# A change to a kernel

A Trainium2 kernel in raw Bass. Each change is traced through the code before it is run; then its result is given, and at the end why.

## The inputs

From the reference program:

~~~python
kernel_name = 'mk_hybrid_d1_jaxref_r8_1a0be8'
~~~

The reference program's inputs, by name, type and shape:

~~~text
L0_attn_a_x: float32 [8, 512, 128]
L0_attn_a_w_qkv: float32 [384, 128]
L0_attn_a_w_gated: float32 [128, 128]
L0_attn_a_w_proj: float32 [128, 128]
L0_attn_a_gn_weight: float32 [128]
L0_attn_a_gn_bias: float32 [128]
L0_attn_b_log_dt: float32 [128, 1]
L0_attn_b_log_A_real: float32 [128, 16]
L0_attn_b_A_imag: float32 [128, 16]
L0_attn_b_B: float32 [128, 16, 2]
L0_attn_b_C: float32 [128, 16, 2]
L0_attn_b_D: float32 [128]
L0_ffn_router_w: float32 [128, 4]
L0_ffn_router_b: float32 [4]
L0_ffn_w1: float32 [4, 128, 512]
L0_ffn_w3: float32 [4, 128, 512]
L0_ffn_w2: float32 [4, 512, 128]
~~~

## The kernel

This version passes the check below. Parts that the changes do not touch are left out, as marked.

~~~python
from contextlib import ExitStack
import numpy as np
import concourse.bass as bass
from concourse import mybir
F32 = mybir.dt.float32
F32R = mybir.dt.float32r
ALU = mybir.AluOpType
ACT = mybir.ActivationFunctionType
AX_X = mybir.AxisListType.X
P = 128
B, T, C = 8, 512, 128
NC = T // P
H, HD = 16, 8
HG = 4
E, F = 4, 512
FC = F // P
NCH = E * FC
NS = 16
EPS = 1e-5
PER_TURN = (28, 54, 38)
BEHIND = 3
LATE, PARTS = 16 * 5, 16 * 6
# ... lines 23 to 48 left out
    def __init__(self, eng, sem):
        self.eng, self.sem, self.base, self.k, self.loops = eng, sem, 0, 0, 0
    def did(self, ins):
        ins.then_inc(self.sem, 1)
        self.k += 1
    def link(self, ins):
        self.did(ins)
        self.wait()
    def wait(self, back=0):
        self.eng.wait_ge(self.sem, self.base + self.k - back)
def steps(eng, own, first, step, last):
    first()
    if own is None:
        with eng.Fori(0, (B - 2) // 2) as j:
            step(2 * j + 1, 1)
            step(2 * j + 2, 0)
    else:
        k0, per = own.k, PER_TURN[own.loops]
        with eng.Fori(0, (B - 2) // 2) as j:
            own.base, own.k = k0 + j * per, 0
            step(2 * j + 1, 1)
            step(2 * j + 2, 0)
            assert own.k == per, own.k
        own.base, own.k = 0, k0 + (B - 2) // 2 * per
        own.loops += 1
    last()
def build(nc, x, w5, wv, wp, gn, log_dt, log_a, a_im, bc, cc, dd, rw, rb, w1, w3, w2,
          rope, causal, same_head, head_mean, onehot, ident, lower, out):
    ctx = ExitStack()
    with ctx:
        def sem(name):
            return ctx.enter_context(nc.semaphore(name))
        def alloc(stack, name, shape, dt=F32):
            return stack.enter_context(nc.sbuf_tensor(name, shape, dt))
        bank = [ctx.enter_context(nc.psum_tensor(f"bank{i}", [P, 512], F32)) for i in range(8)]
        gate_rows = nc.dram_tensor("gate_rows", (2, 2, P * NC * E), F32, kind="Internal").ap()
        X = alloc(ctx, "X", [P, B, NC, C])
        W1 = [alloc(ctx, f"W1{s}", [P, E, F], F32R) for s in ("hi", "lo")]
        W3 = [alloc(ctx, f"W3{s}", [P, E, F], F32R) for s in ("hi", "lo")]
        ID = alloc(ctx, "ID", [P, P])
# ... lines 89 to 95 left out
        RW = alloc(ctx, "RW", [P, P])
        RB = alloc(ctx, "RB", [P, 1, E])
        LG = alloc(ctx, "LG", [P, NC, E])
        LD = alloc(ctx, "LD", [P, NC, E])
        LE = alloc(ctx, "LE", [P, NC, E])
        mx = alloc(ctx, "mx", [P, NC])
        GT = alloc(ctx, "GT", [P, NC, E, E])
        EQ = alloc(ctx, "EQ", [P, NC, E, E])
        LOWER = alloc(ctx, "LOWER", [P, NC, E, E])
# ... lines 105 to 107 left out
        G = alloc(ctx, "G", [P, NC, E])
        EULER = alloc(ctx, "EULER", [P, NS])
        xs = [[alloc(ctx, f"x{s}0", [P, T], F32R) for s in ("hi", "lo")]]
        GB = [alloc(ctx, "GB0", [P, T, E])]
        att = ExitStack()
        with att:
            QE = [alloc(att, f"QE{i}", [P, H, T]) for i in range(2)]
# ... lines 115 to 117 left out
            RP = alloc(att, "RP", [P, 4, T])
            CAUS = alloc(att, "CAUS", [P, HG, P])
            SAME = alloc(att, "SAME", [P, P])
            HMEAN = alloc(att, "HMEAN", [P, P])
            ONEHOT = alloc(att, "ONEHOT", [P, H])
            GN = alloc(att, "GN", [P, 2])
# ... lines 124 to 126 left out
            V = [alloc(att, f"V{i}", [P, NC, C]) for i in range(2)]
            VE = [alloc(att, f"VE{i}", [P, NC, HG, C]) for i in range(2)]
            PR = alloc(att, "PR", [P, 8, HG, P])
            t1 = alloc(att, "t1", [P, T])
            t2 = alloc(att, "t2", [P, T])
            SG = [alloc(att, f"SG{i}", [P, T]) for i in range(2)]
# ... lines 133 to 145 left out
        DD = alloc(ctx, "DD", [P, 1])
        DT = alloc(ctx, "DT", [P, 1])
        L2 = alloc(ctx, "L2", [P, B, 2, NS])
        tmp = alloc(ctx, "tmp", [P, B, 2, NS])
        K = alloc(ctx, "K", [P, B])
# ... lines 151 to 157 left out
        XT = alloc(ctx, "XT", [P, B, T])
        DK = alloc(ctx, "DK", [P, B, P])
# ... lines 160 to 166 left out
        half_set, zero_set, ve_zero, euler_set = (
            sem("half_set"), sem("zero_set"), sem("ve_zero"), sem("euler_set"))
        w_hi, w_lo = ([sem(f"w_{s}{i}") for i in range(3)] for s in ("hi", "lo"))
        dve_own, pool_own = sem("dve_own"), sem("pool_own")
        a_ve, a_rs, a_xn = sem("a_variance"), sem("a_rstd"), sem("a_normed")
        KINDS = {"T": 1, "q": 1, "k": 1, "v": 1, "kt": 1, "gn": 0, "proj": 0, "qs": 0, "ks": 0, "g": 0}
# ... lines 173 to 177 left out
        sc_ready, sc_copied, p_dve, p_pool, pv_done = (
            sem("sc_ready"), sem("sc_copied"), sem("p_dve"), sem("p_pool"), sem("pv_done"))
        st_ready, st_sb, y_sb = sem("st_ready"), sem("st_sb"), sem("y_sb")
        gm_ready, gv_ready, gr_ready, og_ready, x1_done = (
            sem("gm_ready"), sem("gv_ready"), sem("gr_ready"), sem("og_ready"), sem("x1_done"))
# ... lines 183 to 189 left out
        def read_of(kind, m):
            return {"T": (xnT_ready, m + 1), "v": (v_ready, 5 * m + 5), "kt": (ktok_ready, m + 1),
                    "q": (rope_done, 4 * m + 1), "qs": (rope_done, 4 * m + 2),
                    "k": (rope_done, 4 * m + 3), "ks": (rope_done, 4 * m + 4),
                    "g": (sg_ready, m + 1), "gn": (gn_read, m + 1), "proj": (x1_done, m + 1)}[kind]
# ... lines 195 to 209 left out
        def ready_for(eng, kind, m):
            eng.wait_ge(made[kind], m + 1)
            return bank[6 + KINDS[kind]]
        def wait_apart(eng, semaphore, value):
            if not isinstance(value, int):
                value = eng.to_reg(value)
                eng.wait_ge(x_first, 16)
            eng.wait_ge(semaphore, value)
        def batch(m):
            return X[:, m:m + 1] if isinstance(m, int) else X[:, bass.ds(m, 1)]
        def tiles(m):
            return [batch(m)[:, 0, c, :] for c in range(NC)]
        def beside(k, *parts):
            for part in parts:
                if k in part:
                    part[k]()
        def begun(i, n):
            return not (isinstance(i, int) and i < n)
# ... lines 228 to 253 left out
            def gates_out(g, p):
                sp.wait_ge(mix["gates"], g + 1)
                row = gate_rows[0, p]
                sp.dma_start(row.rearrange("(c q e) -> q c e", c=NC, e=E), G[:])\
                    .then_inc(mix["gst"], 16)
                sp.wait_ge(mix["gst"], 16 * (g + 1))
                sp.dma_start(GB[p][:].rearrange("q t e -> q (t e)"),
                             row.partition_broadcast(P)).then_inc(mix["gld"], 16)
            def s4d_parts():
                sp.wait_ge(sc_ready, 16 * B)
                parts = ((DT[:], log_dt), (rows[:, 0], log_a), (rows[:, 1], a_im),
                         (BC4[:, 0:2], bc), (BC4[:, 2:4], cc),
                         (DD[:], dd.rearrange("(h o) -> h o", o=1)))
                for dst, src in parts:
                    sp.dma_start(dst, src).then_inc(par_in, 16)
                assert 16 * len(parts) == PARTS
# ... lines 270 to 281 left out
        def _(pe):
            def front_T(m, p):
                pe.wait_ge(a_xn, m + 1)
                ps = free_for(pe, "T", m)
                for c in range(NC):
                    mm = pe.transpose(ps[:, c * P:(c + 1) * P], xn[:, c, :], ID[:])
                mm.then_inc(made["T"], 1)
            def project(kind, i, m, p):
                ps = free_for(pe, kind, m)
                pe.wait_ge(xnT_ready, m + 1)
                pe.matmul(ps[:], Wq5[:, i, :], xnT[:], start=True, stop=True).then_inc(made[kind], 1)
            def project_v(m, p):
                ps = free_for(pe, "v", m)
                for c in range(NC):
                    mm = pe.matmul(ps[:, c * P:(c + 1) * P], xnT[:, c * P:(c + 1) * P], Wv[:],
                                   start=True, stop=True)
                mm.then_inc(made["v"], 1)
            def front_kt(m, p):
                ps = free_for(pe, "kt", m)
                pe.wait_ge(qk_ready, 2 * m + 2)
                for c in range(NC):
                    mm = pe.transpose(ps[:, c * P:(c + 1) * P], kT[p][:, c * P:(c + 1) * P], ID[:])
                mm.then_inc(made["kt"], 1)
# ... lines 305 to 321 left out
            def state(n, p, c):
                pe.wait_ge(ktok_ready, n + 1)
                if begun(3 * n + c, 1):
                    pe.wait_ge(st_sb, 3 * n + c)
                pe.matmul(bank[5][:, 0:C], ktok[p][:, c, :], V[p][:, c, :], start=(c == 0),
                          stop=(c == 2), skip_group_check=True).then_inc(st_ready, 1)
            def mix_v(n, p, c):
                cs = slice(c * P, (c + 1) * P)
                if c == 0 and begun(n, 1):
                    pe.wait_ge(y_sb, n)
                if c:
                    pe.wait_ge(st_sb, 3 * n + c)
                    pe.matmul(bank[4][:, cs], STsb[:, c, :], qT[p][:, cs], start=True, stop=False,
                              skip_group_check=True)
                pe.wait_ge(p_dve, 12 * n + 3 * c + 3)
                pe.wait_ge(p_pool, 4 * n + c + 1)
                for i in range(HG):
                    for hg in range(HG):
                        mm = pe.matmul(bank[4][32 * hg:32 * hg + 32, cs],
                                       VE[p][:, c, i, 32 * hg:32 * hg + 32],
                                       PR[:, (4 * c + hg) % 8, i, :],
                                       start=(c == 0 and i == 0), stop=(i == HG - 1),
                                       skip_group_check=True)
                mm.then_inc(pv_done, 1)
            def group_mean(m):
                pe.wait_ge(gm_ready, m + 1)
                ps = free_for(pe, "gn", m)
                pe.matmul(ps[:, 0:2], HMEAN[:], gmv[:], start=True, stop=True).then_inc(made["gn"], 1)
            def project_out(m):
                pe.wait_ge(og_ready, m + 1)
                ps = free_for(pe, "proj", m)
                for c in range(NC):
                    mm = pe.matmul(ps[:, c * P:(c + 1) * P], og[:, c * P:(c + 1) * P], Wp[:],
                                   start=True, stop=True)
                mm.then_inc(made["proj"], 1)
            def step(n, p, extra={}, front=True, tail=True):
                q = 1 - p
                for s in range(16):
                    scores(n, p, s)
                    if s in (4, 7, 10):
                        state(n, p, s // 3 - 1)
                    if s == 1 and tail:
                        mix_v(n - 1, q, 3)
                    if s == 4 and tail:
                        group_mean(n - 1)
                    if s == 5:
                        if front:
                            front_T(n + 1, q)
                        mix_v(n, p, 0)
                    if s == 8 and tail:
                        project_out(n - 1)
                    if s == 9:
                        mix_v(n, p, 1)
                    if s == 13:
                        mix_v(n, p, 2)
                    if front:
                        for at, kind, i in ((7, "q", 0), (9, "qs", 1), (10, "k", 2), (11, "ks", 3),
                                            (13, "g", 4)):
                            if s == at:
                                project(kind, i, n + 1, q)
                        if s == 12:
                            project_v(n + 1, q)
                        if s == 14:
                            front_kt(n + 1, q)
                    beside(s, extra)
            def tile_T(g):
                pe.wait_ge(mix["xn"], g + 1)
                if begun(g, 1):
                    pe.wait_ge(mix["lr"], g)
                for c in range(NC):
                    mm = pe.transpose(bank[7][:, c * P:(c + 1) * P], xn[:, c, :], ID[:])
                mm.then_inc(mix["T"], 1)
            def logits(g):
                pe.wait_ge(mix["xT"], g + 1)
                pe.wait_ge(mix["hx"], g + 1)
                for c in range(NC):
                    mm = pe.matmul(bank[7][:, c * P:(c + 1) * P], xnT[:, c * P:(c + 1) * P],
                                   RW[:], start=True, stop=True)
                mm.then_inc(mix["lg"], 1)
            def split_product(ps, w, cols, v, start, stop):
                for a, (i, j) in enumerate(((0, 0), (0, 1), (1, 0))):
                    mm = pe.matmul(ps[:], w[i][cols], v[j][:], start=(start and a == 0),
                                   stop=(stop and a == 2))
                return mm
            def up(g, p, k):
                e, m = divmod(k, FC)
                cols = (slice(None), e, slice(m * P, (m + 1) * P))
                i = NCH * g + k
                if begun(i, 2):
                    pe.wait_ge(mix["sa"], i - 1)
                split_product(bank[k % 2], W1, cols, xs[p], True, True).then_inc(mix["a"], 1)
                if begun(i, 2):
                    pe.wait_ge(mix["h"], i - 1)
                split_product(bank[2 + k % 2], W3, cols, xs[p], True, True).then_inc(mix["b"], 1)
            def down(g, k):
                e, m = divmod(k, FC)
                if m == 0 and begun(4 * g + e, 2):
                    pe.wait_ge(mix["og"], 4 * g + e - 1)
                pe.wait_ge(mix["lo"], NCH * g + k + 1)
                mm = split_product(bank[4 + e % 2], W2, (slice(None), k, slice(None)), hs[k % 4],
                                   m == 0, m == FC - 1)
                if m == FC - 1:
                    mm.then_inc(mix["o"], 1)
            def tile_back(g):
                pe.wait_ge(mix["os"], g + 1)
                for c in range(NC):
                    mm = pe.transpose(bank[6][:, c * P:(c + 1) * P],
                                      oacc[:, c * P:(c + 1) * P], ID[:])
                mm.then_inc(mix["ob"], 1)
            def turn(b):
                pe.wait_ge(s_xn, b + 1)
                pe.wait_ge(mix["lr"], b + 3)
                for c in range(NC):
                    mm = pe.transpose(bank[7][:, c * P:(c + 1) * P], xns[:, c, :], ID[:])
                mm.then_inc(s_T, 1)
            def convolve(b):
                pe.wait_ge(s_xT, b + 1)
                pe.wait_ge(dk_ready, b + 1)
                pe.wait_ge(mix["xd"], B - 2 if b < 2 else B - 1 if b < B - 2 else B)
                if b:
                    pe.wait_ge(x3_done, b)
                for c in range(NC):
                    cs = slice(c * P, (c + 1) * P)
                    for l in range(b + 1):
                        mm = pe.matmul(bank[6][:, cs], XT[:, b - l, cs], DK[:, l, :],
                                       start=(l == 0), stop=(l == b))
                mm.then_inc(s_y, 1)
            def front_at(g, later=0):
                return {7 + later: lambda: tile_T(g), 10 + later: lambda: logits(g)}
            def tail_at(g):
                return {0: lambda: down(g, NCH - 3), 1: lambda: down(g, NCH - 2),
                        2: lambda: down(g, NCH - 1), 5: lambda: tile_back(g)}
            def turn_at(b):
                return {14: lambda: turn(b)}
            def mixture_step(g, p, *others):
                pe.wait_ge(mix["lx"], g + 1)
                for k in range(NCH):
                    up(g, p, k)
                    if k >= BEHIND:
                        down(g, k - BEHIND)
                    beside(k, *others)
            def first_step(n, p):
                mixture_step(n, p, tail_at(n - 1), front_at(n + 1), turn_at(n - 1))
            def second_step(n, p):
                mixture_step(B + n, p, tail_at(B + n - 1), front_at(B + n + 1),
                             {4: lambda: pe.wait_ge(x3_done, B)})
            pe.wait_ge(att_in, 32)
            front_T(0, 0)
            for kind, i in (("q", 0), ("qs", 1), ("k", 2), ("ks", 3)):
                project(kind, i, 0, 0)
            pe.wait_ge(rope_in, 48)
            project_v(0, 0)
            project("g", 4, 0, 0)
            front_kt(0, 0)
            pe.wait_ge(ve_zero, 2)
            pe.wait_ge(v_ready, 5)
            pe.wait_ge(late_in, LATE)
            pe.wait_ge(zero_set, 5)
            steps(pe, None, lambda: step(0, 0, tail=False), step, lambda: step(
                B - 1, 1, {5: lambda: tile_T(0), 9: lambda: logits(0)}, front=False))
            pe.wait_ge(p_dve, 3 * NC * B)
            pe.wait_ge(w_lo[0], 1)
            pe.wait_ge(w_lo[1], 1)
            steps(pe, None, lambda: mixture_step(0, 0, front_at(1), {
                0: lambda: mix_v(B - 1, 1, 3), 2: lambda: (
                    group_mean(B - 1), pe.wait_ge(w_lo[2], 1), pe.wait_ge(y_sb, B)),
                6: lambda: project_out(B - 1)}), first_step,
                lambda: mixture_step(B - 1, 1, {
                    1: lambda: convolve(0), 3: lambda: convolve(1),
                    5: lambda: pe.wait_ge(x3_done, 2), 8: lambda: convolve(2),
                    10: lambda: convolve(3), 12: lambda: convolve(4), 14: lambda: convolve(5)},
                    tail_at(B - 2), front_at(B, 1), turn_at(B - 2)))
            steps(pe, None, lambda: mixture_step(B, 0, tail_at(B - 1), front_at(B + 1), {
                10: lambda: convolve(B - 2), 14: lambda: turn(B - 1),
                15: lambda: convolve(B - 1)}), second_step,
                lambda: mixture_step(2 * B - 1, 1, tail_at(2 * B - 2)))
            for k in (0, 1, 2, 5):
                tail_at(2 * B - 1)[k]()
        @block.scalar
        def _(act):
            def spread(m, p, k):
                hg, i = divmod(k, 3)
                h = 4 * hg + (0, 2, 3)[i]
                if k == 0:
                    act.wait_ge(qk_ready, 2 * m + 1)
                nc.scalar.activation(QE[p][:, h, :], qT[p][:], ACT.Copy,
                                     scale=ONEHOT[:, h:h + 1]).then_inc(qe_act, 1)
            def copy_T(m):
                ps = ready_for(act, "T", m)
                nc.scalar.activation(xnT[:], ps[:], ACT.Copy).then_inc(xnT_ready, 1)
            def copy_v(m, p):
                ps = ready_for(act, "v", m)
                nc.scalar.activation(V[p][:].rearrange("p c h -> p (c h)"), ps[:], ACT.Copy)\
                    .then_inc(v_ready, 1)
                pv = ps[:].rearrange("p (c g i d) -> p c g i d", c=NC, g=HG, i=HG)
                vv = VE[p][:].rearrange("p c i (g j d) -> p c i g j d", g=HG, j=HG)
                for i in range(HG):
                    nc.scalar.activation(vv[:, :, i, :, i, :], pv[:, :, :, i, :], ACT.Copy)\
                        .then_inc(v_ready, 1)
            def gate(m, p):
                ps = ready_for(act, "g", m)
                nc.scalar.activation(SG[p][:], ps[:], ACT.Silu).then_inc(sg_ready, 1)
            def copy_kt(m, p):
                ps = ready_for(act, "kt", m)
                nc.scalar.activation(ktok[p][:].rearrange("p c h -> p (c h)"), ps[:], ACT.Copy)\
                    .then_inc(ktok_ready, 1)
            def copy_scores(n, c):
                k = 4 * n + c
                if begun(k, 2):
                    act.wait_ge(pv_done, k - 1)
                act.wait_ge(sc_ready, 16 * n + 4 * c + 4)
                nc.scalar.activation(PR[:, (4 * c + 3) % 8].rearrange("p i t -> p (i t)"), bank[3][:],
                                     ACT.Copy).then_inc(sc_copied, 1)
            def read_y(m):
                act.wait_ge(pv_done, 4 * m + 4)
                nc.scalar.activation(Ysb[:], bank[4][:], ACT.Copy).then_inc(y_sb, 1)
            def step(n, p, extra={}, front=True, tail=True):
                q = 1 - p
                if tail:
                    read_y(n - 1)
                copy_scores(n, 0)
                if front:
                    copy_T(n + 1)
                beside(0, extra)
                copy_scores(n, 1)
                beside(1, extra)
                if front:
                    for k in range(3):
                        spread(n + 1, q, k)
                copy_scores(n, 2)
                beside(2, extra)
                if front:
                    for k in range(3, 6):
                        spread(n + 1, q, k)
                    copy_v(n + 1, q)
                    gate(n + 1, q)
                copy_scores(n, 3)
                if front:
                    for k in range(6, 12):
                        spread(n + 1, q, k)
                    copy_kt(n + 1, q)
            def first():
                copy_T(0)
                for k in range(12):
                    spread(0, 0, k)
                    if k == 2:
                        copy_v(0, 0)
                        gate(0, 0)
                        copy_kt(0, 0)
                step(0, 0, tail=False)
            def high(i, dst, raw):
                act.wait_ge(w_in[i], 16)
                nc.scalar.activation(dst[0][:], raw, ACT.Copy).then_inc(w_hi[i], 1)
            def mixture_front(g, p):
                act.wait_ge(mix["T"], g + 1)
                if begun(g, 1):
                    act.wait_ge(mix["lx"], g)
                    act.wait_ge(mix["lg"], g)
                nc.scalar.activation(xnT[:], bank[7][:], ACT.Copy).then_inc(mix["xT"], 1)
                if begun(g, 2):
                    act.wait_ge(mix["b"], NCH * (g - 1))
                nc.scalar.activation(xs[p][0][:], bank[7][:], ACT.Copy).then_inc(mix["hx"], 1)
            def hidden_high(g, k):
                act.wait_ge(mix["h"], NCH * g + k + 1)
                nc.scalar.activation(hs[k % 4][0][:], hf[k % 2][:], ACT.Copy)\
                    .then_inc(mix["hi"], 1)
            def turned(b):
                act.wait_ge(s_T, b + 1)
                dst = XT[:, b, :] if isinstance(b, int) else (
                    XT[:, bass.ds(b, 1), :].rearrange("p o t -> p (o t)"))
                nc.scalar.activation(dst, bank[7][:], ACT.Copy).then_inc(s_xT, 1)
            def diagonal(l):
                act.wait_ge(k_ready, 1)
                nc.scalar.activation(DK[:, l, :], ID[:], ACT.Copy, scale=K[:, l:l + 1])\
                    .then_inc(dk_ready, 1)
            def front_at(g, p, later=0):
                return {8 + later: lambda: mixture_front(g, p)}
            def tail_at(g):
                return {0: lambda: hidden_high(g, NCH - 1)}
            def turn_at(b):
                return {15: lambda: turned(b)}
            def mixture_step(g, p, *others):
                for k in range(NCH):
                    i = NCH * g + k
                    act.wait_ge(mix["a"], i + 1)
                    if begun(i, 2):
                        act.wait_ge(mix["h"], i - 1)
                    nc.scalar.activation(sa[k % 2][:], bank[k % 2][:], ACT.Silu)\
                        .then_inc(mix["sa"], 1)
                    if k:
                        hidden_high(g, k - 1)
                    beside(k, *others)
            def first_step(n, p):
                mixture_step(n, p, tail_at(n - 1), front_at(n + 1, 1 - p), turn_at(n - 1))
            def second_step(n, p):
                mixture_step(B + n, p, tail_at(B + n - 1), front_at(B + n + 1, 1 - p))
            act.wait_ge(rope_in, 48)
            act.wait_ge(ve_zero, 2)
            steps(act, None, first, step, lambda: step(B - 1, 1, {
                0: lambda: high(0, W1, W1raw), 1: lambda: (high(1, W3, W3raw), mixture_front(0, 0)),
                2: lambda: high(2, W2, W2raw)}, front=False))
            read_y(B - 1)
            steps(act, None, lambda: mixture_step(0, 0, front_at(1, 1)), first_step,
                  lambda: mixture_step(B - 1, 1, tail_at(B - 2), front_at(B, 0, 1), turn_at(B - 2),
                                       {k: lambda k=k: diagonal(k) for k in range(B)}))
            steps(act, None, lambda: mixture_step(B, 0, tail_at(B - 1), front_at(B + 1, 1), {
                15: lambda: turned(B - 1)}), second_step,
                lambda: mixture_step(2 * B - 1, 1, tail_at(2 * B - 2)))
            tail_at(2 * B - 1)[0]()
        @block.vector
        def _(dve):
            own = Own(dve, dve_own)
            tt, ts, stt = nc.vector.tensor_tensor, nc.vector.tensor_scalar, nc.vector.scalar_tensor_tensor
            def norm_stats(src, st, mv_, ve, ready):
                for c in range(NC):
                    own.did(nc.vector.bn_stats(st[:, c, :], src[c]))
                wait_apart(dve, dve_own, own.base + own.k)
                for c in range(NC):
                    own.did(nc.vector.bn_aggr(mv_[:, c, :], st[:, c, :]))
                own.wait()
                ts(ve, mv_[:, :, 1], EPS, None, ALU.add).then_inc(ready, 1)
            def norm_apply(dst, src, mv_, rs, done):
                for c in range(NC):
                    a = ts(dst[:, c, :], src[c], mv_[:, c, 0:1], rs[:, c:c + 1],
                           ALU.subtract, ALU.mult)
                a.then_inc(done, 1)
            def a_stats(m):
                if isinstance(m, int):
                    dve.wait_ge(*[(x_first, 16), (x_second, 16)][m])
                norm_stats(tiles(m), stats, mv, veps[:], a_ve)
            def a_apply(m):
                dve.wait_ge(a_rs, m + 1)
                if begun(m, 1):
                    dve.wait_ge(made["T"], m)
                norm_apply(xn, tiles(m), mv, rstd, a_xn)
            def rope_half(m, p, kind, i, dst):
                ps = ready_for(dve, kind, m)
                if kind == "q" and begun(m, 2):
                    dve.wait_ge(og_ready, m - 1)
                if kind == "k":
                    dve.wait_ge(qk_ready, 2 * m + 1)
                tt(dst[:], ps[:], RP[:, i, :], ALU.mult).then_inc(rope_done, 1)
            def rope_add(m, dst, i):
                dve.wait_ge(rope_done, 4 * m + 2 * i + 2)
                tt(dst[:], t1[:], t2[:], ALU.add).then_inc(qk_ready, 1)
            def mask(n, p, s):
                c, hg = divmod(s, HG)
                if hg == 3:
                    return
                if hg == 0 and begun(4 * n + c, 2):
                    dve.wait_ge(pv_done, 4 * n + c - 1)
                dve.wait_ge(sc_ready, 16 * n + s + 1)
                tt(PR[:, s % 8], bank[hg][:].rearrange("p (i t) -> p i t", i=HG), CAUS[:],
                   ALU.mult).then_inc(p_dve, 1)
            def state(n, p, c):
                dve.wait_ge(st_ready, 3 * n + c)
                if begun(n, 1):
                    dve.wait_ge(pv_done, 4 * (n - 1) + c + 1)
                tt(STsb[:, c, :], bank[5][:, 0:C], SAME[:], ALU.mult).then_inc(st_sb, 1)
            def group_a(m):
                dve.wait_ge(y_sb, m + 1)
                own.did(nc.vector.bn_stats(gs6[:], Ysb[:]))
                wait_apart(dve, dve_own, own.base + own.k)
                own.link(nc.vector.bn_aggr(gmv[:], gs6[:]))
                stt(out=gmv[:, 1:2], in0=gmv[:, 0:1], scalar=gmv[:, 0:1], in1=gmv[:, 1:2],
                    op0=ALU.mult, op1=ALU.add).then_inc(gm_ready, 1)
            def group_b(m):
                ps = ready_for(dve, "gn", m)
                nc.vector.tensor_copy(gst[:], ps[:, 0:2]).then_inc(gn_read, 1)
                dve.wait_ge(gn_read, m + 1)
                own.link(stt(out=gsm[:, 0:1], in0=gst[:, 0:1], scalar=gst[:, 0:1], in1=gst[:, 1:2],
                             op0=ALU.mult, op1=ALU.subtract))
                ts(gsm[:, 1:2], gsm[:, 0:1], -1.0, EPS, ALU.mult, ALU.add).then_inc(gv_ready, 1)
            def group_c(m, p):
                dve.wait_ge(gr_ready, m + 1)
                own.link(tt(gsm[:, 3:4], gsm[:, 2:3], GN[:, 0:1], ALU.mult))
                own.link(stt(out=gsm[:, 4:5], in0=gst[:, 0:1], scalar=gsm[:, 3:4], in1=GN[:, 1:2],
                             op0=ALU.mult, op1=ALU.subtract))
                dve.wait_ge(sg_ready, m + 1)
                own.link(ts(t1[:], Ysb[:], gsm[:, 3:4], gsm[:, 4:5], ALU.mult, ALU.subtract))
                tt(og[:], t1[:], SG[p][:], ALU.mult).then_inc(og_ready, 1)
            def add_to_x(m, ps, done):
                xb = batch(m).rearrange("p o c h -> p (o c h)")
                tt(xb, ps[:], xb, ALU.add).then_inc(done, 1)
            def residual(m):
                add_to_x(m, ready_for(dve, "proj", m), x1_done)
            def step(n, p, extra={}, front=True, tail=True):
                q = 1 - p
                for s in range(16):
                    mask(n, p, s)
                    if s == 0 and front:
                        a_stats(n + 1)
                    if s in (5, 8, 11):
                        state(n, p, s // 3)
                    if s == 2 and tail:
                        group_a(n - 1)
                    if s == 3 and front:
                        a_apply(n + 1)
                    if s == 5 and tail:
                        group_b(n - 1)
                    if s == 6 and tail:
                        group_c(n - 1, q)
                    if s == 8 and tail:
                        residual(n - 1)
                    if front:
                        if s == 7:
                            rope_half(n + 1, q, "q", 0, t1)
                        if s == 9:
                            rope_half(n + 1, q, "qs", 1, t2)
                            rope_add(n + 1, qT[q], 0)
                        if s == 10:
                            rope_half(n + 1, q, "k", 2, t1)
                        if s == 11:
                            rope_half(n + 1, q, "ks", 3, t2)
                            rope_add(n + 1, kT[q], 1)
                    beside(s, extra)
            def first():
                a_stats(0)
                a_apply(0)
                dve.wait_ge(rope_in, 48)
                rope_half(0, 0, "q", 0, t1)
                rope_half(0, 0, "qs", 1, t2)
                rope_add(0, qT[0], 0)
                rope_half(0, 0, "k", 2, t1)
                rope_half(0, 0, "ks", 3, t2)
                rope_add(0, kT[0], 1)
                dve.wait_ge(late_in, LATE)
                step(0, 0, tail=False)
                dve.wait_ge(x_rest, 16 * (B - 2))
            def low_part(i, dst, raw):
                dve.wait_ge(w_hi[i], 1)
                tt(dst[1][:], raw, dst[0][:].bitcast(F32), ALU.subtract).then_inc(w_lo[i], 1)
            def m_stats(g, b):
                norm_stats(tiles(b), stats, mv, veps[:], mix["ve"])
            def m_normed(g, b):
                dve.wait_ge(mix["rs"], g + 1)
                if begun(g, 1):
                    dve.wait_ge(mix["T"], g)
                norm_apply(xn, tiles(b), mv, rstd, mix["xn"])
            def s_normed(b):
                dve.wait_ge(s_rs, b + 1)
                dve.wait_ge(mix["T"], b + 3)
                norm_apply(xns, tiles(b), smv, srs, s_xn)
            def low_x(g, p):
                dve.wait_ge(mix["hx"], g + 1)
                tt(xs[p][1][:], xnT[:], xs[p][0][:].bitcast(F32), ALU.subtract)\
                    .then_inc(mix["lx"], 1)
            def route_a(g):
                dve.wait_ge(mix["lg"], g + 1)
                tt(LG[:], bank[7][:].rearrange("p (c e) -> p c e", c=NC)[:, :, 0:E],
                   RB[:].to_broadcast([P, NC, E]), ALU.add).then_inc(mix["lr"], 1)
            def route_b(g):
                dve.wait_ge(mix["lr"], g + 1)
                own.did(nc.vector.tensor_reduce(mx[:], LG[:], AX_X, ALU.max))
                lj = LG[:].unsqueeze(2).to_broadcast([P, NC, E, E])
                li = LG[:].unsqueeze(3).to_broadcast([P, NC, E, E])
                own.did(tt(GT[:], lj, li, ALU.is_gt))
                own.did(tt(EQ[:], lj, li, ALU.is_equal))
            def route_c(g):
                own.wait()
                tt(LD[:], LG[:], mx[:].unsqueeze(2).to_broadcast([P, NC, E]), ALU.subtract)\
                    .then_inc(mix["ld"], 1)
                own.did(tt(EQ[:], EQ[:], LOWER[:], ALU.mult))
            def route_d():
                own.wait()
                own.did(tt(GT[:], GT[:], EQ[:], ALU.add))
            def route_e():
                own.wait()
                own.did(nc.vector.tensor_reduce(rank[:], GT[:], AX_X, ALU.add))
            def route_f(g):
                own.wait()
                dve.wait_ge(mix["le"], g + 1)
                own.did(stt(out=pm[:], in0=rank[:], scalar=1.5, in1=LE[:],
                            op0=ALU.is_lt, op1=ALU.mult))
            def route_g(g):
                own.wait()
                own.link(nc.vector.tensor_reduce(smr[:], pm[:], AX_X, ALU.add))
                own.link(nc.vector.reciprocal(smr[:], smr[:]))
                if begun(g, 1):
                    dve.wait_ge(mix["gst"], 16 * g)
                tt(G[:], pm[:], smr[:].unsqueeze(2).to_broadcast([P, NC, E]), ALU.mult)\
                    .then_inc(mix["gates"], 1)
            def hidden(g, k):
                i = NCH * g + k
                dve.wait_ge(mix["sa"], i + 1)
                dve.wait_ge(mix["b"], i + 1)
                if begun(i, 2):
                    dve.wait_ge(mix["lo"], i - 1)
                tt(hf[k % 2][:], bank[2 + k % 2][:], sa[k % 2][:], ALU.mult)\
                    .then_inc(mix["h"], 1)
            def low(g, k):
                dve.wait_ge(mix["hi"], NCH * g + k + 1)
                tt(hs[k % 4][1][:], hf[k % 2][:], hs[k % 4][0][:].bitcast(F32), ALU.subtract)\
                    .then_inc(mix["lo"], 1)
            def gated(g, p, e):
                if e == 0:
                    dve.wait_ge(mix["gld"], 16 * (g + 1))
                    if begun(g, 1):
                        dve.wait_ge(mix["ob"], g)
                o = 4 * g + e
                dve.wait_ge(mix["o"], o + 1)
                dst = oacc if e == 0 else otmp
                tt(dst[:], bank[4 + e % 2][:], GB[p][:, :, e], ALU.mult).then_inc(mix["og"], 1)
                dve.wait_ge(mix["og"], o + 1)
                if e:
                    a = tt(oacc[:], oacc[:], otmp[:], ALU.add)
                    if e == E - 1:
                        a.then_inc(mix["os"], 1)
                    else:
                        own.did(a)
            def m_residual(g, b):
                dve.wait_ge(mix["ob"], g + 1)
                add_to_x(b, bank[6], mix["xd"])
            def s_stats(b):
                wait_apart(dve, mix["xd"], b + 1)
                norm_stats(tiles(b), sst, smv, sve[:], s_ve)
            def s_residual(b):
                dve.wait_ge(s_y, b + 1)
                add_to_x(b, bank[6], x3_done)
            def front_at(g, b, p, later=0):
                return {1 + 2 * later: lambda: m_stats(g, b), 4 + later: lambda: m_normed(g, b),
                        9 + later: lambda: low_x(g, p), 12 + later: lambda: route_a(g),
                        13 + later: lambda: route_b(g), 14 + later: lambda: route_c(g)}
            def gates_at(g):
                return {0: lambda: (route_d(), route_e()), 1: lambda: route_f(g),
                        2: lambda: route_g(g)}
            def tail_at(g, b, p):
                return {0: lambda: low(g, NCH - 1), 3: lambda: gated(g, p, E - 1),
                        6: lambda: m_residual(g, b)}
            def turn_at(b):
                return {8: lambda: s_stats(b), 10: lambda: s_normed(b)}
            def mixture_step(g, p, *others):
                for k in range(NCH):
                    hidden(g, k)
                    if k:
                        low(g, k - 1)
                    if k in (7, 11, 15):
                        gated(g, p, k // 4 - 1)
                    beside(k, gates_at(g), *others)
            def first_step(n, p):
                q = 1 - p
                mixture_step(n, p, tail_at(n - 1, n - 1, q), front_at(n + 1, n + 1, q),
                             turn_at(n - 1))
            def second_step(n, p):
                q = 1 - p
                mixture_step(B + n, p, tail_at(B + n - 1, n - 1, q),
                             front_at(B + n + 1, n + 1, q))
            nc.vector.memset(half[:], -0.5).then_inc(half_set, 1)
            nc.vector.memset(RW[:], 0.0).then_inc(zero_set, 1)
            for i in range(HG):
                nc.vector.memset(bank[i][:], 0.0).then_inc(zero_set, 1)
            steps(dve, own, first, step, lambda: step(B - 1, 1, {
                0: lambda: m_stats(0, 0), 3: lambda: m_normed(0, 0), 8: lambda: low_part(1, W3, W3raw),
                10: lambda: (low_x(0, 0), dve.wait_ge(ffn_in, 48)), 11: lambda: route_a(0),
                12: lambda: route_b(0), 13: lambda: route_c(0)}, front=False))
            low_part(2, W2, W2raw)
            steps(dve, own, lambda: mixture_step(0, 0, front_at(1, 1, 1), {
                0: lambda: group_a(B - 1), 3: lambda: group_b(B - 1),
                5: lambda: group_c(B - 1, 1), 7: lambda: residual(B - 1)}), first_step,
                lambda: mixture_step(B - 1, 1, {2: lambda: s_residual(0)},
                                     tail_at(B - 2, B - 2, 0), front_at(B, 0, 0, 1), turn_at(B - 2), {
                    4: lambda: s_residual(1), 9: lambda: s_residual(2), 11: lambda: s_residual(3),
                    13: lambda: s_residual(4), 15: lambda: s_residual(5)}))
            steps(dve, own, lambda: mixture_step(B, 0, tail_at(B - 1, B - 1, 1),
                                                 front_at(B + 1, 1, 1), {
                11: lambda: s_residual(B - 2), 7: lambda: s_stats(B - 1), 10: lambda: s_normed(B - 1),
                15: lambda: s_residual(B - 1)}), second_step,
                lambda: mixture_step(2 * B - 1, 1, tail_at(2 * B - 2, B - 2, 0)))
            tail = tail_at(2 * B - 1, B - 1, 1)
            for k in (0, 3, 6):
                tail[k]()
        @block.gpsimd
        def _(pool):
            own = Own(pool, pool_own)
            tt, ts = nc.gpsimd.tensor_tensor, nc.gpsimd.tensor_scalar
            def spread(m, p, hg):
                h = 4 * hg + 1
                if hg == 0:
                    wait_apart(pool, qk_ready, 2 * m + 1)
                ts(QE[p][:, h, :], qT[p][:], ONEHOT[:, h:h + 1], None, ALU.mult).then_inc(qe_pool, 1)
            def inverse_root(ready, k, out_, in_, n, done):
                pool.wait_ge(ready, k + 1)
                tt(out_, in_, half[:, 0:n], ALU.pow).then_inc(done, 1)
            def mask(n, c):
                pool.wait_ge(sc_copied, 4 * n + c + 1)
                pr = PR[:, (4 * c + 3) % 8]
                tt(pr, pr, CAUS[:], ALU.mult).then_inc(p_pool, 1)
            def layer_root(m):
                inverse_root(a_ve, m, rstd[:], veps[:], NC, a_rs)
            def group_root(m):
                inverse_root(gv_ready, m, gsm[:, 2:3], gsm[:, 1:2], 1, gr_ready)
            def step(n, p, extra={}, front=True, tail=True):
                if front:
                    layer_root(n + 1)
                mask(n, 0)
                if tail:
                    group_root(n - 1)
                beside(0, extra)
                mask(n, 1)
                beside(1, extra)
                for c in (2, 3):
                    if front:
                        spread(n + 1, 1 - p, 2 * c - 4)
                    mask(n, c)
                    beside(c, extra)
                    if front:
                        spread(n + 1, 1 - p, 2 * c - 3)
            def first():
                layer_root(0)
                for hg in range(HG):
                    spread(0, 0, hg)
                pool.wait_ge(late_in, LATE)
                step(0, 0, tail=False)
            def kernel_terms():
                pool.wait_ge(par_in, PARTS)
                free = [2]
                def new():
                    free[0] += 1
                    return rows[:, free[0] - 1, :]
                def mul(a, b):
                    o = new()
                    own.link(tt(o, a, b, ALU.mult))
                    return o
                def add(a, b, op=ALU.add, o=None):
                    o = new() if o is None else o
                    own.link(tt(o, a, b, op))
                    return o
                def lin(a, m, c):
                    o = new()
                    own.link(ts(o, a, m, c, ALU.mult, ALU.add))
                    return o
                def exp(a):
                    o = new()
                    own.link(tt(o, EULER[:], a, ALU.pow))
                    return o
                ld = new()
                own.link(nc.gpsimd.tensor_copy(ld, DT[:].to_broadcast([P, NS])))
                dt_ = exp(ld)
                zr = lin(mul(dt_, exp(rows[:, 0, :])), -0.5, 0.0)
                zi = lin(mul(dt_, rows[:, 1, :]), 0.5, 0.0)
                one = lin(zr, -1.0, 1.0)
                zi2 = mul(zi, zi)
                den = add(mul(one, one), zi2)
                minus = lin(zr, 0.0, -1.0)
                iden = new()
                own.link(tt(iden, den, minus, ALU.pow))
                ar = mul(add(lin(mul(zr, zr), -1.0, 1.0), zi2, ALU.subtract), iden)
                ai = mul(lin(zi, 2.0, 0.0), iden)
                br, bi, cr, ci = (BC4[:, i] for i in range(4))
                pr_ = add(mul(br, cr), mul(bi, ci), ALU.subtract)
                pi_ = add(mul(br, ci), mul(bi, cr))
                w = lin(mul(dt_, iden), 0.5, 0.0)
                er, ei = mul(w, one), mul(w, zi)
                add(mul(pr_, er), mul(pi_, ei), ALU.subtract, L2[:, 0, 0, :])
                add(mul(pr_, ei), mul(pi_, er), ALU.add, L2[:, 0, 1, :])
                return ar, ai, add, mul, lin
            def kernel_powers(re, im, add, mul, lin):
                for k in range(3):
                    n = 1 << k
                    low, high = L2[:, 0:n], L2[:, n:2 * n]
                    rv, iv = (v.unsqueeze(1).to_broadcast([P, n, NS]) for v in (re, im))
                    u, v = tmp[:, 0:n, 0, :], tmp[:, 0:n, 1, :]
                    own.did(tt(u, low[:, :, 1, :], iv, ALU.mult))
                    own.did(tt(v, low[:, :, 1, :], rv, ALU.mult))
                    own.did(tt(high[:, :, 0, :], low[:, :, 0, :], rv, ALU.mult))
                    own.link(tt(high[:, :, 1, :], low[:, :, 0, :], iv, ALU.mult))
                    own.did(tt(high[:, :, 0, :], high[:, :, 0, :], u, ALU.subtract))
                    own.link(tt(high[:, :, 1, :], high[:, :, 1, :], v, ALU.add))
                    if k < 2:
                        re, im = (add(mul(re, re), mul(im, im), ALU.subtract),
                                  lin(mul(re, im), 2.0, 0.0))
                w = NS // 2
                while w:
                    own.link(tt(L2[:, :, 0, 0:w], L2[:, :, 0, 0:w], L2[:, :, 0, w:2 * w], ALU.add))
                    w //= 2
                own.did(tt(K[:, 0:1], L2[:, 0, 0, 0:1], DD[:], ALU.add))
                nc.gpsimd.tensor_copy(K[:, 1:B], L2[:, 1:B, 0, 0]).then_inc(k_ready, 1)
            def m_root(g):
                inverse_root(mix["ve"], g, rstd[:], veps[:], NC, mix["rs"])
            def s_root(b):
                inverse_root(s_ve, b, srs[:], sve[:], NC, s_rs)
            def low_part(i, dst, raw):
                pool.wait_ge(w_hi[i], 1)
                tt(dst[1][:], raw, dst[0][:].bitcast(F32), ALU.subtract).then_inc(w_lo[i], 1)
            def exps(g):
                pool.wait_ge(mix["ld"], g + 1)
                e16 = EULER[:, 0:NC * E].rearrange("p (c e) -> p c e", e=E)
                tt(LE[:], e16, LD[:], ALU.pow).then_inc(mix["le"], 1)
            def first_step(n, p):
                m_root(n + 1)
                s_root(n - 1)
                exps(n + 1)
            def second_step(n, p):
                m_root(B + n + 1)
                exps(B + n + 1)
            pool.wait_ge(half_set, 1)
            for v in VE:
                nc.gpsimd.memset(v[:], 0.0).then_inc(ve_zero, 1)
            nc.gpsimd.memset(EULER[:], float(np.e)).then_inc(euler_set, 1)
            pool.wait_ge(euler_set, 1)
            pool.wait_ge(rope_in, 48)
            def last():
                m_root(0)
                step(B - 1, 1, {1: lambda: low_part(0, W1, W1raw), 3: lambda: exps(0)}, front=False)
            steps(pool, None, first, step, last)
            group_root(B - 1)
            m_root(1)
            terms = kernel_terms()
            exps(1)
            kernel_powers(*terms)
            steps(pool, None, lambda: None, first_step, lambda: (
                m_root(B), s_root(B - 2), exps(B)))
            m_root(B + 1)
            s_root(B - 1)
            exps(B + 1)
            steps(pool, None, lambda: None, second_step, lambda: None)
def launch_arrays(inputs):
    def f(name):
        return np.ascontiguousarray(inputs[name])
    w = f("L0_attn_a_w_qkv")
    swap = np.arange(C) ^ 1
    q, k, v = w[0:C], w[C:2 * C], w[2 * C:]
    w5 = np.stack([q.T, q[swap].T, k.T, k[swap].T, f("L0_attn_a_w_gated").T], axis=1)
    arrays = {
        "x": f("L0_attn_a_x"), "w5": w5, "wv": v.T, "wp": f("L0_attn_a_w_proj").T,
        "gn": np.stack([f("L0_attn_a_gn_weight"), f("L0_attn_a_gn_bias")], axis=1),
        "log_dt": f("L0_attn_b_log_dt"), "log_a": f("L0_attn_b_log_A_real"), "a_im": f("L0_attn_b_A_imag"),
        "bc": f("L0_attn_b_B").transpose(0, 2, 1), "cc": f("L0_attn_b_C").transpose(0, 2, 1), "dd": f("L0_attn_b_D"),
        "rw": f("L0_ffn_router_w"), "rb": f("L0_ffn_router_b"),
        "w1": f("L0_ffn_w1"), "w3": f("L0_ffn_w3"), "w2": f("L0_ffn_w2"),
    }
    arrays |= constants()
    return {n: np.ascontiguousarray(a) for n, a in arrays.items()}
def kernel(**inputs):
    import concourse.bacc as bacc
    from concourse.bass_utils import run_bass_kernel_spmd
    nc = bacc.Bacc("TRN2", target_bir_lowering=False, num_devices=1)
    arrays = launch_arrays(inputs)
    args = [nc.dram_tensor(n, a.shape, mybir.dt.from_np(a.dtype), kind="ExternalInput").ap()
            for n, a in arrays.items()]
    out = nc.dram_tensor("out", (B, T, C), F32, kind="ExternalOutput").ap()
    build(nc, *args, out)
    return run_bass_kernel_spmd(nc, [arrays], core_ids=[0]).results[0]["out"]
~~~

## The check

Each version is built for the chip and then run in the instruction-level simulator with its race detector on. The run must end, and the outputs must be finite and agree with the reference within bounds. A version can fail by a data race, a semaphore race, a deadlock, NaN or inf, wrong values, a read of memory that it has not written, or a refusal by the build. The simulator fills memory that was never written with NaN and refuses most reads of bytes that still belong to an earlier tile.

## Change 1, to the kernel above

~~~diff
--- before.py
+++ after.py
@@ -484,8 +484,8 @@
             pe.wait_ge(w_lo[1], 1)
             steps(pe, None, lambda: mixture_step(0, 0, front_at(1), {
                 0: lambda: mix_v(B - 1, 1, 3), 2: lambda: (
-                    group_mean(B - 1), pe.wait_ge(w_lo[2], 1), pe.wait_ge(y_sb, B)),
-                6: lambda: project_out(B - 1)}), first_step,
+                    pe.wait_ge(w_lo[2], 1), pe.wait_ge(y_sb, B)),
+                3: lambda: group_mean(B - 1), 8: lambda: project_out(B - 1)}), first_step,
                 lambda: mixture_step(B - 1, 1, {
                     1: lambda: convolve(0), 3: lambda: convolve(1),
                     5: lambda: pe.wait_ge(x3_done, 2), 8: lambda: convolve(2),
@@ -876,8 +876,8 @@
                 12: lambda: route_b(0), 13: lambda: route_c(0)}, front=False))
             low_part(2, W2, W2raw)
             steps(dve, own, lambda: mixture_step(0, 0, front_at(1, 1, 1), {
-                0: lambda: group_a(B - 1), 3: lambda: group_b(B - 1),
-                5: lambda: group_c(B - 1, 1), 7: lambda: residual(B - 1)}), first_step,
+                0: lambda: group_a(B - 1), 4: lambda: group_b(B - 1),
+                6: lambda: group_c(B - 1, 1), 9: lambda: residual(B - 1)}), first_step,
                 lambda: mixture_step(B - 1, 1, {2: lambda: s_residual(0)},
                                      tail_at(B - 2, B - 2, 0), front_at(B, 0, 0, 1), turn_at(B - 2), {
                     4: lambda: s_residual(1), 9: lambda: s_residual(2), 11: lambda: s_residual(3),
@@ -1024,8 +1024,8 @@
                 m_root(0)
                 step(B - 1, 1, {1: lambda: low_part(0, W1, W1raw), 3: lambda: exps(0)}, front=False)
             steps(pool, None, first, step, last)
+            m_root(1)
             group_root(B - 1)
-            m_root(1)
             terms = kernel_terms()
             exps(1)
             kernel_powers(*terms)
~~~

### Trace

1. The hunks.
- TensorE, `mixture_step(0, 0)`: `group_mean(7)` moves from slot 2 to 3, `project_out(7)` from 6 to 8; both write bank[6] (`KINDS` gn, proj = 0) and touch `gm_ready`, `og_ready`, `made`.
- VectorE, `mixture_step(0, 0)`: `group_b(7)` 3→4, `group_c(7, 1)` 5→6, `residual(7)` 7→9; touches `gst`, `gsm`, `t1`, `og`, `SG[1]`, `X[:,7]`, `dve_own`.
- GpSimd: `m_root(1)` now precedes `group_root(7)`; touches `rstd`, `veps`, `gsm[:,2:3]`, `mix["ve"]`, `mix["rs"]`, `gv_ready`, `gr_ready`.

2. New slot tables; `beside` runs after each k's main work, `front_at` before the extras.
- PE: 0 mix_v(7,1,3); 2 waits; 3 group_mean; 7 tile_T(1); 8 project_out; 10 logits(1). up(0,k) at every k, down(0,k-3) from k=3.
- DVE: 0 route_d, route_e, group_a; 1 route_f(0), m_stats(1); 2 route_g(0); 4 m_normed(1), group_b; 6 group_c; 7 gated(0,0,0); 9 low_x(1), residual; 11 gated(0,0,1).
- Pool: exps(0) (end of `last`), m_root(1), group_root(7), kernel_terms.

3. Was the Pool swap needed, and does it close a cycle? At DVE slot 4 `m_normed(1)` waits `mix["rs"] >= 2` before `group_b(7)` raises `gv_ready` to 8. Pool runs `m_root(1)` first, waiting `mix["ve"] >= 2`, raised by `m_stats(1)` at DVE slot 1. Slot 1's `route_f(0)` needs `mix["le"] >= 1` from `exps(0)`, already issued earlier on Pool. Then `group_root(7)` waits `gv_ready >= 8` (slot 4) and `group_c` at slot 6 waits `gr_ready >= 8`. Each wait points backwards in DVE order.

4. PE against DVE waits.
- group_mean at PE 3 needs `gm_ready >= 8` (DVE slot 0). group_b at DVE 4 needs `made["gn"] >= 8` (PE 3); before it hidden(0,4) needs `b >= 5`, up(0,4), which needs `h >= 3` from DVE slot 2. down(0,0) needs `lo >= 1` (DVE slot 1).
- tile_T(1) at PE 7 needs `mix["xn"] >= 2` (DVE 4).
- project_out at PE 8 needs `og_ready >= 8` (DVE 6). Preceding it, up(0,8) needs `h >= 7` (DVE 6), down(0,5) needs `lo >= 6` (DVE 6). DVE 6 needs `b >= 7` (PE 6) and `hi >= 6`.
- residual at DVE 9 needs `made["proj"] >= 8` (PE 8). low_x(1) ahead of it needs `hx >= 2` from ScalarE slot 8, which needs T 2 (PE 7), `lx >= 1`, `lg >= 1`. No PE slot needs a DVE slot later than its own predecessor, so the graph is acyclic.

5. Bank 6. group_mean(7) writes after `free_for(pe, "gn", 7)`; its body is left out and its argument is unchanged. The earlier reader of bank 6 is `residual(6)`, ahead of `group_a(7)` on DVE. project_out waits `og_ready >= 8`, raised after `dve.wait_ge(gn_read, 8)` in group_b, so the gn read has completed. The next write is `tile_back(0)` at PE slot 5 of step 1, waiting `mix["os"] >= 1`, raised at DVE slot 3 of step 1, after residual(7). Between them `route_c(1)` does `own.wait()` on later VectorE instructions and `gated` waits on `og`. The Trainium skill, "PSUM — Partial Sum Buffer", states VectorE's queue is strict FIFO; residual sits about ten slots ahead.

6. Storage reuse: `att` closes (lines 133–145 left out), so mixture buffers may overlay attention buffers; the layout is not printed. Residual touches only bank 6 and X. group_c touches t1, Ysb, SG[1], og, GN at slot 6, still before `gated(0,0,0)` writes `oacc` at slot 7, and `own.link` on t1 completes before. project_out reads `og` and `Wp` now at PE 8. Could `oacc` (DVE 7) overlap them? In the old order project_out sat at PE 6; gated(0,0,0) waits `o >= 1` from down(0,3) at PE 6, issued before the `beside` call, so that wait did not order them even then; `b >= 8` in hidden(0,7), from up(0,7) behind project_out, did, and with project_out at PE 8 no longer does. The write of `otmp` at DVE 11 follows residual's wait on `made["proj"]` at DVE 9. `xs` and `GB` lengths disagree with `xs[1]`, `GB[1]` use: the second entries come from the omitted lines. `xs[1][0]` is written by ScalarE slot 8 after T 2 only; formerly tile_T(1) came after project_out(7), now it precedes it. If `xs[1]` overlays `og` or `Wp`, that order is lost. `xs[1][1]` (low_x, DVE 9) now precedes residual's wait too, but hidden(0,9) ahead of it waits `b >= 10`, from up(0,9) behind project_out. `GB[1]` is loaded after route_g(1), later than DVE 9. Whether `xs[1]` overlaps `og`/`Wp` is not printed; group_c completes before PE 8 but not provably before tile_T(1)'s dependants except through `h >= 7`... up(0,7) needs only `h >= 6`, while ScalarE slot 8 needs `a >= 9`; up(0,8) issues W1 after down(0,4) and tile_T, and its silu needs `h >= 7`, raised by hidden(0,6) just before group_c. So an overlay of `xs[1][0]` on t1, SG[1] or og would be unordered too.

7. Counts. The moved blocks stay in `first`, outside the loop: `own.k` totals and `PER_TURN` are unchanged. `rstd` overwrite by m_root(1) follows `ve >= 2`, after m_normed(0). X[:,7] is next read by m_stats(7), many steps later.

8. Weighing. No deadlock or semaphore miscount appears in printed lines. The riskiest new access is ScalarE's `xs[1][0]` write no longer trailing project_out(7); it is a race only under an unprinted overlay. The printed bank-6 reuse is closed by `og_ready` and `mix["os"]`. Forecast: passes, with a data race as the remaining risk.

Verdict before the run: it passes the check (chance of passing: 66 in 100).

### Result

The version passed the check.

## Why change 1 passed

A near version deadlocked:

~~~text
DeadlockException: Deadlock detected!
simulate(): machine quiescent with 30 timeline(s) still parked — deadlock:
  core 0 I-1265: parked on SemWait { wait: SyncWait { sync_type: semaphore, id: 185, ant_name: Some("m_h"), wait_mode: sem_ge_imm, wait_value: Some(6), wait_reg: None }, receive_overhead_ns: 29 }
  core 0 I-3577: parked on SemWait { wait: SyncWait { sync_type: semaphore, id: 185, ant_name: Some("m_h"), wait_mode: sem_ge_imm, wait_value: Some(6), wait_reg: None }, receive_overhead_ns: 8 }
[cut]
~~~

From that version to this one:

~~~diff
--- before.py
+++ after.py
@@ -1025,6 +1025,6 @@
                 step(B - 1, 1, {1: lambda: low_part(0, W1, W1raw), 3: lambda: exps(0)}, front=False)
             steps(pool, None, first, step, last)
+            m_root(1)
             group_root(B - 1)
-            m_root(1)
             terms = kernel_terms()
             exps(1)
~~~

The easiest place to break was a wait cycle between VectorE and GpSimd. `beside(k, gates_at(g), *others)` runs `front_at(1, 1, 1)` before the extras. With `group_b(B - 1)` moved to slot 4, `m_normed(1, 1)` comes first in that slot and waits `mix["rs"] >= 2`, which only `m_root(1)` raises. `gv_ready` reaches 8 only in `group_b(7)`, behind that wait.

In the near version GpSimd ran `group_root(B - 1)` first, waiting `gv_ready >= 8`, with `m_root(1)` queued behind it. Each engine waited on the other.

VectorE therefore stopped in slot 4 after `hidden(0, 4)`, with `mix["h"]` (likely `m_h`) at 5. Both printed waits ask for 6. They are likely ScalarE's `hidden_high(0, 5)` (5 + 1) and TensorE's `up(0, 7)` (7 − 1), both downstream of the cycle. The cut message does not name the cycle's own pair.

The passing kernel had the same GpSimd order, protected by `group_b` at slot 3, ahead of `m_normed` at 4. Putting `m_root(1)` above `group_root(B - 1)` restores a valid order: it needs only `mix["ve"] >= 2`, from `m_stats(1, 1)` in slot 1.

The rule comes from the code: a `wait_ge` holds what follows it on that engine, so both engines must take the two handshakes in a compatible order.

The trace in hindsight. Step 3 decided it; the near deadlock confirms the swap was needed.

Step 4, "hidden(0,4) needs `b >= 5`, up(0,4), which needs `h >= 3` from DVE slot 2", is right. Step 5, "residual sits about ten slots ahead": `route_c(1)` is at slot 14, five after slot 9; ten holds only for `gated` at slot 3 of the next step.

Step 6 is wrong in two places. "after T 2 only" leaves out the `lx` and `lg` waits that step 4 lists, and ScalarE's own waits in slot 8. "an overlay of `xs[1][0]` on t1, SG[1] or og would be unordered too" fails for `group_c`: `hidden_high(0, 7)` runs ahead of `mixture_front(1, 1)` in ScalarE slot 8 and waits `mix["h"] >= 8`, which `hidden(0, 7)` raises in DVE slot 7, behind `group_c` in VectorE's FIFO queue. Only the reads of `og` and `Wp` by `project_out(7)` stay unordered against that write.

Steps 5 and 6 rested on left-out lines: `free_for` and the overlay layout. The race detector raised nothing for the `xs[1]` overlay doubt or bank 6, which settles both for the simulator only; the chip was not run.

To carry over. When a slot move puts a signalling block behind a wait on the same engine, as `group_b` behind `m_normed`, list the order in which the partner engine takes the same handshakes and check that the two orders agree. Within one slot, the argument order of `beside` decides which block runs first.
